# A change to a kernel

A Trainium2 kernel in raw Bass. Each change is traced through the code before it is run; then its result is given, and at the end why.

## The inputs

The reference program's inputs, by name, type and shape:

~~~text
x: float32 [16, 256, 128]
ctx_1024: float32 [16, 1601, 128]
L0_attn_Wqk: float32 [128, 256]
L0_attn_bqk: float32 [256]
L0_attn_Wv: float32 [128, 128]
L0_attn_bv: float32 [128]
L0_attn_Wn: float32 [128, 16]
L0_attn_bn: float32 [16]
L0_attn_Wo: float32 [128, 128]
L0_attn_bo: float32 [128]
L0_xattn_Wq: float32 [128, 128]
L0_xattn_Wk: float32 [128, 128]
L0_xattn_Wv: float32 [128, 128]
L0_xattn_Wo: float32 [128, 128]
L0_ffn_wqkv: float32 [2, 128, 1536]
L0_ffn_q_scale: float32 [2, 64]
L0_ffn_k_scale: float32 [2, 64]
L0_ffn_wo: float32 [2, 512, 128]
L0_ffn_ln_g: float32 [2, 128]
L0_ffn_ln_b: float32 [2, 128]
L0_ffn_w1: float32 [2, 128, 682]
L0_ffn_b1: float32 [2, 682]
L0_ffn_w2: float32 [2, 341, 128]
L0_ffn_b2: float32 [2, 128]
~~~

## The kernel

This version passes the check below. Parts that the changes do not touch are left out, as marked.

~~~python
from contextlib import ExitStack
import concourse.bass as bass
from concourse import mybir
from concourse.bass import ds
F32 = mybir.dt.float32
BF16 = mybir.dt.bfloat16
I32 = mybir.dt.int32
ALU = mybir.AluOpType
ACT = mybir.ActivationFunctionType
AX = mybir.AxisListType
P = 128
B, S, D = 16, 256, 128
T = B * S
H, HD = 16, 8
HG, HL = 4, 4
PARTS = 3
# ... lines 17 to 19 left out
CTX = 1601
ST = (CTX + P - 1) // P
CTXP = ST * P
KCH = CTXP // HG
VCH = [(0, 4), (4, 7), (7, 10), (10, 13)]
CH = 512
NCH = T // CH
FH, FD = 8, 64
# ... lines 28 to 31 left out
HC = (HID + P - 1) // P
# ... lines 33 to 35 left out
        self.eng, self.sem, self.per, self.base, self.n = eng, sem, per, 0, 0
    def turn(self, i):
        assert self.n in (0, self.per), (self.n, self.per)
        self.base, self.n = i * self.per, 0
# ... lines 40 to 43 left out
    def wait(self, n=None):
        self.eng.wait_ge(self.sem, self.base + (self.n if n is None else n))
def layer_norm(nc, tag, norms, src, dst, loads=(), zeros=(), gain=None, source=None,
# ... lines 47 to 51 left out
    with ExitStack() as ctx:
        sb = lambda name, shape, dt: ctx.enter_context(nc.sbuf_tensor(f"{tag}_{name}", shape, dt))
        ps = lambda name, shape: ctx.enter_context(nc.psum_tensor(f"{tag}_{name}", shape, F32))
        sem = lambda name: ctx.enter_context(nc.semaphore(f"{tag}_{name}"))
# ... lines 56 to 62 left out
        at = [slice(n * CH, (n + 1) * CH) for n in range(NCH)]
# ... lines 64 to 68 left out
        block = ctx.enter_context(nc.Block())
        if loads or source is not None:
            @block.sync
            def _(sp):
                if source is not None:
                    for n in range(NCH):
                        sp.dma_start(src[:, at[n]], source[:, at[n]]).then_inc(arrived[n], 16)
                for tile, dram in loads:
                    sp.dma_start(tile, dram).then_inc(landed, 16)
                if loads:
                    sp.wait_ge(landed, 16 * len(loads))
        if zeros:
            @block.gpsimd
            def _(pool):
                for n, ap in enumerate(zeros):
                    pool.memset(ap, 0.0).then_inc(cleared, 1)
                    pool.wait_ge(cleared, n + 1)
# ... lines 86 to 92 left out
            def project_out(n):
                oT, wo, _ = project
                if n >= 3:
                    pe.wait_ge(added, n - 2)
                pe.matmul(wide[n % 3][:, :], wo, oT[:, at[n]], start=True, stop=True).then_inc(out_ready, 1)
# ... lines 98 to 154 left out
            def add(n):
                dve.wait_ge(out_ready, n + 1)
                dve.scalar_tensor_tensor(src[:, at[n]], wide[n % 3][:, :], project[2], src[:, at[n]],
                                         ALU.add, ALU.add).then_inc(added, 1)
# ... lines 159 to 182 left out
        def _(act):
            def log(g):
                act.wait_ge(var_ready, base + 4 * g + 4)
                act.activation(rstd[g][:, :], var[g][:, :], ACT.Ln, bias=eps[:, 0:1]).then_inc(log_ready, 1)
            act.activation(early[:, :], eps[:, :], ACT.Ln)
            for g in range(NG):
                for n in range(4 * g, 4 * g + 4):
                    if n >= 4:
                        act.wait_ge(var_ready, base + n - 3)
                    act.wait_ge(centered, base + n + 1)
                    act.activation(square[n % 4][:, :], dst[:, at[n]], ACT.Square).then_inc(square_ready, 1)
                log(g)
                act.wait_ge(log_ready, run * NG + g + 1)
                act.activation(rstd[g][:, :], rstd[g][:, :], ACT.Exp, scale=-0.5).then_inc(guess_ready, 1)
                act.wait_ge(guess_ready, (run * NG + g) * 2 + 1)
                act.activation(rsquare[g][:, :], rstd[g][:, :], ACT.Square).then_inc(guess_ready, 1)
def retention(nc, zT, w, vb):
    CK = 64
    NB = 3
    with ExitStack() as ctx:
        sb = lambda name, shape, dt=F32: ctx.enter_context(nc.sbuf_tensor(f"r_{name}", shape, dt))
        ps = lambda name, shape: ctx.enter_context(nc.psum_tensor(f"r_{name}", shape, F32))
        sem = lambda name: ctx.enter_context(nc.semaphore(f"r_{name}"))
# ... lines 206 to 219 left out
        psk, pss = even[:, S:2 * S], odd[:, 0:3 * D].rearrange("p (c n) -> p c n", n=D)
# ... lines 221 to 223 left out
        kv_ready, v_set, scored, summed = sem("kv_ready"), sem("v_set"), sem("scored"), sem("summed")
        masked, state_ready, mixed, o_ready = sem("masked"), sem("state_ready"), sem("mixed"), sem("o_ready")
        block = ctx.enter_context(nc.Block())
        @block.tensor
        def _(pe):
            def project(n):
                u, at = n % NB, slice(n * S, (n + 1) * S)
# ... lines 231 to 241 left out
                for t in range(2):
                    ins = pe.matmul(pskv[:, t, :], zT[:, n * S + t * P:n * S + (t + 1) * P], w["wkv"][:, :],
                                    start=True, stop=True)
                ins.then_inc(kv_projected, 1)
            def score(n):
                u = n % NB
                pe.wait_ge(k_ready, n + 1)
                pe.wait_ge(qm_ready, HL * (n + 1))
                for t in range(2):
                    for e in range(2):
                        at = slice((2 * t + e) * CK, (2 * t + e + 1) * CK)
                        for g in range(HG):
                            ins = pe.matmul(sc[g][CK * e:CK * (e + 1), t, :, :], k32[u][32 * g:32 * g + 32, at],
                                            qm[u][32 * g:32 * g + 32, :, at], start=True, stop=True)
                ins.then_inc(scored, 1)
            def sum_states(n):
                x = kv[n % NB]
                pe.wait_ge(kv_ready, n + 1)
                if n >= 1:
                    pe.wait_ge(o_ready, 2 * n)
# ... lines 262 to 264 left out
                pe.matmul(pss[:, 0, :], x[0:CK, 0, 0:D], x[0:CK, 0, D:2 * D], start=True, stop=True).then_inc(summed, 1)
            def mix(n):
# ... lines 267 to 274 left out
                pe.wait_ge(v_set, HL * (n + 1))
                pe.wait_ge(masked, HG * (n + 1))
                for t in range(2):
                    for m in range(HL):
                        for e in range(2):
                            rows = slice(CK * e, CK * (e + 1))
                            for g in range(HG):
                                ins = pe.matmul(pso[e][32 * g:32 * g + 32, t * CK:(t + 1) * CK], vb[u][rows, t, g, m, :],
                                                pm[g][rows, t, m, :], start=False, stop=(m == HL - 1),
                                                skip_group_check=True)
                ins.then_inc(mixed, 1)
# ... lines 286 to 294 left out
        def _(act):
# ... lines 296 to 306 left out
            def take_out(n):
                act.wait_ge(mixed, n + 1)
                to = zT[:, n * S:(n + 1) * S].rearrange("p (t e q) -> p t e q", e=2, q=CK)
                for e in range(2):
                    act.activation(to[:, :, e, :], pso[e].rearrange("p (t q) -> p t q", q=CK), ACT.Copy).then_inc(o_ready, 1)
# ... lines 312 to 325 left out
        def _(dve):
            def tokens(n):
                dve.wait_ge(kv_projected, n + 1)
                dve.tensor_tensor(kv[n % NB][:, :, :], pskv[:, :, :],
                                  w["bkv"][:, :].unsqueeze(1).broadcast_to([P, 2, 2 * D]), ALU.add).then_inc(kv_ready, 1)
            def queries(n):
                dve.wait_ge(n_exp, n + 1)
                dve.scalar_tensor_tensor(q32[n % NB][:, :], psnq[:, 1, :], w["bq"][:, 0:1], inv_n[n % NB][:, :],
                                         ALU.add, ALU.mult).then_inc(q_ready, 1)
            def mask(n, g):
                if g == 0:
                    dve.wait_ge(scored, n + 1)
                rows = lambda x: x[:, :, :, :].rearrange("p t m q -> p (t m) q")
                dve.tensor_tensor(rows(pm[g]), rows(sc[g]), w["causal"][:, :].unsqueeze(1).broadcast_to([P, 2 * HL, CK]),
                                  ALU.mult).then_inc(masked, 1)
            def keep_states(n):
                dve.wait_ge(summed, n + 1)
                dve.tensor_tensor(state[:, :, :], pss, w["same_head"][:, :].unsqueeze(1).broadcast_to([P, 3, D]),
# ... lines 344 to 347 left out
            for n in range(B):
                mask(n, 0)
                keep_states(n)
                for g in range(1, HG):
                    mask(n, g)
                if n + 2 < B:
                    tokens(n + 2)
                    queries(n + 2)
        @block.gpsimd
        def _(pool):
            for n in range(B):
                u = n % NB
                pool.wait_ge(kv_ready, n + 1)
                if n >= NB:
                    pool.wait_ge(mixed, n - NB + 1)
                for m in range(HL):
                    pool.tensor_copy(vb[u][:, :, :, m, HD * m:HD * (m + 1)],
                                     kv[u][:, :, D:2 * D].rearrange("p t (g m d) -> p t g m d", g=HG, m=HL)[:, :, :, m, :]
                                     ).then_inc(v_set, 1)
# ... lines 367 to 405 stand in the diff
                body(2 * i + 1, 1, i)
                body(2 * i + 2, 0, i + 1)
            body(B - 1, 1, B // 2 - 1, last=True)
        @block.sync
# ... lines 410 to 436 stand in the diff
            sp.wait_ge(stacked[1], B // 2 * PACKED)
        @block.tensor
        def _(pe):
# ... lines 440 to 464 stand in the diff
                if not (isinstance(n, int) and n == 0 and p < 1):
                    pe.wait_ge(weighed, n * UNITS + (0, 1)[p] if p < 2 else n * UNITS + 2 * p - 1)
                for e in range(2):
# ... lines 468 to 475 stand in the diff
                if p == 0 and not (isinstance(n, int) and n == 0):
                    pe.wait_ge(o_ready, n)
                pe.wait_ge(weighed, n * UNITS + 2 * p + 2)
                for e in range(2):
                    u = 2 * p + e
                    g, j = divmod(u, ST)
                    if j == 0:
                        pe.wait_ge(v_set, n * HG + g + 1)
                    for r in range(HL):
                        ins = pe.matmul(acc[32 * r:32 * r + 32, 0:S], v[:, j, g, r, :],
                                        probs[SLOT[p]][r // 2][:, r % 2, e, :], start=(u == 0), stop=(u == UNITS - 1))
                ins.then_inc(mixed, 1)
# ... lines 488 to 520 stand in the diff
                    before = max((q for q in range(p) if SLOT[q] == SLOT[p]), default=None)
                    if before is None:
                        before = max(q for q in range(PAIRS) if SLOT[q] == SLOT[p]) - PAIRS
                    act.wait_ge(scored, n * PAIRS + p + 1)
# ... lines 525 to 563 stand in the diff
                dve.tensor_copy(v[:, :, g, :, HD * g:HD * (g + 1)],
                                vnext[:, :, lo:lo + HL * HD].rearrange("p j (h d) -> p j h d", h=HL)).then_inc(v_set, 1)
# ... lines 566 to 600 stand in the diff
    KEYS = [(0, P), (WINDOW, S)]
    NEWTON = 12
    QK = 2 * FH
    with ExitStack() as ctx:
        sb = lambda name, shape, dt=F32: ctx.enter_context(nc.sbuf_tensor(f"{tag}_{name}", shape, dt))
        ps = lambda name, shape: ctx.enter_context(nc.psum_tensor(f"{tag}_{name}", shape, F32))
        sem = lambda name: ctx.enter_context(nc.semaphore(f"{tag}_{name}"))
        hs, qz, prob = cleared
        tabA, tabB = sb("tabA", [P, 2, 2, FD]), sb("tabB", [P, 2, 2, FD])
        square = sb("square", [P, QK, FD])
        direct = [[sb(f"direct{u}{t}", [P, QK, FD]) for t in range(2)] for u in range(2)]
        raw = [sb(f"raw{t}", [P, QK, FD]) for t in range(2)]
        turned_half = [sb(f"turned_half{t}", [P, QK, FD]) for t in range(2)]
        sumsq, inv_norm = sb("sumsq", [P, 2, QK]), [sb(f"inv_norm{u}", [P, 2, QK]) for u in range(2)]
# ... lines 615 to 621 left out
        oT = sb("oT", [P, FH // 2, S])
# ... lines 623 to 626 left out
        pss = [ps(f"pss{r}", [P, CH]) for r in range(2)]
        pso = ps("pso", [P, FH // 2, S])
        ready, shifted, qk_projected, squared = sem("ready"), sem("shifted"), sem("qk_projected"), sem("squared")
        v_projected, v_ready, summed, raw_ready = sem("v_projected"), sem("v_ready"), sem("summed"), sem("raw_ready")
        straight, halved = sem("straight"), sem("halved")
        joined, newton, scaled = sem("joined"), sem("newton"), [sem(f"scaled{t}") for t in range(2)]
        flipped, placed, scored, masked = sem("flipped"), sem("placed"), sem("scored"), sem("masked")
        negated, exped, inverted, normed = sem("negated"), sem("exped"), sem("inverted"), sem("normed")
        turned, copied, valued, o_ready = sem("turned"), sem("copied"), sem("valued"), sem("o_ready")
        placed_k, out_ready, added = sem("placed_k"), sem("out_ready"), sem("added")
        block = ctx.enter_context(nc.Block())
        def exists(n):
            return not isinstance(n, int) or 0 <= n < B
        def at_least(eng, sem, value):
            if not isinstance(value, int) or value > 0:
                eng.wait_ge(sem, value)
        def turns(eng, body):
            for n in range(-2, 2):
                body(n, n % 2)
            with eng.Fori(1, B // 2 - 1) as i:
                for u in range(2):
                    body(2 * i + u, u)
            for n in range(B - 2, B + 1):
                body(n, n % 2)
# ... lines 651 to 667 left out
        def _(pool):
# ... lines 669 to 675 left out
            def join(n, u, t):
                if exists(n):
                    pool.wait_ge(halved, (2 * n + t) * 2 + 2)
                    pool.wait_ge(straight, 2 * n + t + 1)
                    pool.tensor_tensor(direct[u][t][:, :, :], direct[u][t][:, :, :], turned_half[t][:, :, :],
                                       ALU.add).then_inc(joined, 1)
# ... lines 682 to 688 left out
            def turn(n, u):
                for s in range(NSU):
                    if s == 3:
                        turn_halves(n + 2, 0)
                        join(n + 2, u, 0)
                        turn_halves(n + 2, 1)
                    if s == 4:
                        join(n + 2, u, 1)
                        scale_keys(n + 2, u, 0)
                        scale_keys(n + 2, u, 1)
# ... lines 699 to 701 left out
        def _(pe):
            def project_qk(n, u, t):
                if exists(n):
# ... lines 705 to 710 left out
                    for m in range(2):
                        ins = pe.matmul(psqk[:, m * FH:(m + 1) * FH, :], hs[u][:, t * P:(t + 1) * P],
                                        w["wqkv"][:, m * INNER:(m + 1) * INNER], start=True, stop=True)
                    ins.then_inc(qk_projected, 1)
# ... lines 715 to 722 left out
            def flip(n, u, t):
                if exists(n):
# ... lines 725 to 728 left out
                    for p in range(FH):
                        ins = pe.transpose(psqk[:, 2 * p:2 * p + 2, :].rearrange("p h d -> p (h d)"),
# ... lines 731 to 733 left out
            def score(n, u, s):
                if exists(n):
                    blk, heads = UNIT[s]
                    nh, lo, hi = keys_of(s)
                    if s == 0:
                        pe.wait_ge(placed, 4 * n + 4)
                        pe.wait_ge(placed_k, 2 * n + 2)
                    at_least(pe, masked, n * NSU + s - 1)
                    for m, h in enumerate(heads):
                        ins = pe.matmul(scores_of(pss[s % 2], s)[:, m, :], qz[u][:, h, blk * P:(blk + 1) * P],
                                        kT[u][:, h // 2, lo:hi], start=True, stop=True)
                    ins.then_inc(scored, 1)
            def turn_over(n, u, s):
                if exists(n):
                    pe.wait_ge(normed, n * NSU + s + 1)
                    at_least(pe, copied, n * NSU + s)
                    for m in range(CH // P):
                        ins = pe.transpose(pst[:, m * P:(m + 1) * P], prob[s][:, m * P:(m + 1) * P], w["identity"][:, :])
                    ins.then_inc(turned, 1)
            def value(n, u, s):
                if exists(n):
# ... lines 755 to 760 left out
                    for m, h in enumerate(heads):
                        for j in range(blk + 1):
                            at = (m * (blk + 1) + j) * P
# ... lines 764 to 767 left out
            def project_out(n):
                if exists(n):
                    pe.wait_ge(o_ready, 2 * n + 2)
                    pe.wait_ge(v_ready, 2 * n + 4 if exists(n + 1) else 2 * B)
                    for p in range(FH // 2):
                        ins = pe.matmul(psvy[:, 0:S], w["wo"][:, p, :], oT[:, p, :], start=(p == 0), stop=(p == FH // 2 - 1))
                    ins.then_inc(out_ready, 1)
            def turn(n, u):
                for s in range(NSU):
                    if s == 3:
                        project_out(n - 1)
                    if s == 5:
                        project_v(n + 1, 1 - u, 0)
                    score(*ahead(n, u, s, 3))
                    turn_over(*ahead(n, u, s, -1))
                    if s == 3:
                        project_qk(n + 2, u, 1)
                    value(*ahead(n, u, s, -2))
                    if s == 0:
                        flip(n + 1, 1 - u, 0)
                    if s == 1:
                        flip(n + 1, 1 - u, 1)
                    if s == 2:
                        project_qk(n + 2, u, 0)
                    if s == 5:
                        project_v(n + 1, 1 - u, 1)
# ... lines 794 to 865 left out
            def add(n):
                if exists(n):
                    dve.wait_ge(out_ready, n + 1)
                    at = ds(n * S, S)
                    dve.tensor_tensor(zT[:, at], psvy[:, 0:S], zT[:, at], ALU.add).then_inc(added, 1)
# ... lines 871 to 904 left out
        def _(act):
# ... lines 906 to 933 left out
            def exps(n, u, s):
# ... lines 935 to 938 left out
                for m, h in enumerate(heads):
                    ins = act.activation(probs_of(s)[:, m, :], scores_of(sim[r], s)[:, m, :], ACT.Exp,
# ... lines 941 to 947 left out
            def turn(n, u):
# ... lines 949 to 968 left out
def gated_unit(nc, tag, zT, hs, w, xT=None, out=None):
    with ExitStack() as ctx:
        sb = lambda name, shape, dt=F32: ctx.enter_context(nc.sbuf_tensor(f"{tag}_{name}", shape, dt))
        ps = lambda name, shape: ctx.enter_context(nc.psum_tensor(f"{tag}_{name}", shape, F32))
        sem = lambda name: ctx.enter_context(nc.semaphore(f"{tag}_{name}"))
# ... lines 974 to 978 left out
        affine, up, gelu_ready, gate_ready = sem("affine"), sem("up"), sem("gelu_ready"), sem("gate_ready")
        down, added = sem("down"), sem("added")
        summed, stored = (sem("summed"), sem("stored")) if out is not None else (None, None)
        block = ctx.enter_context(nc.Block())
        if out is not None:
            @block.sync
            def _(sp):
                for n in range(NCH):
                    sp.wait_ge(summed, n + 1)
                    sp.dma_start(out[:, n * CH:(n + 1) * CH], xT[:, n * CH:(n + 1) * CH]).then_inc(stored, 16)
                sp.wait_ge(stored, 16 * NCH)
# ... lines 990 to 996 left out
        def _(pe):
            def widen(n, c):
# ... lines 999 to 1002 left out
                for m, out in ((HC + c, psg[c]), (c, psa[c])):
                    ins = pe.matmul(out[:, :], w["w1"][:, m * P:(m + 1) * P], hs[:, ds(n * CH, CH)],
                                    start=True, stop=True)
                ins.then_inc(up, 1)
            def narrow(n, u):
# ... lines 1008 to 1010 left out
                for c in range(HC):
                    ins = pe.matmul(psy[:, :], w["w2"][:, c, :], gated[u][c][:, :], start=(c == 0), stop=(c == HC - 1))
                ins.then_inc(down, 1)
# ... lines 1014 to 1023 left out
        def _(act):
            with act.Fori(0, NCH) as n:
                for c in range(HC):
                    act.wait_ge(up, HC * n + c + 1)
                    act.activation(gelu[c][:, :], psg[c][:, :], ACT.Gelu,
                                   bias=w["b1"][:, HC + c:HC + c + 1]).then_inc(gelu_ready, 1)
        @block.vector
        def _(dve):
            def add(n):
                dve.wait_ge(down, n + 1)
                at = ds(n * CH, CH)
                dve.scalar_tensor_tensor(zT[:, at], psy[:, :], w["b2"][:, 0:1], zT[:, at],
                                         ALU.add, ALU.add).then_inc(added, 1)
                if out is not None:
                    dve.wait_ge(added, n + 1)
                    dve.tensor_tensor(xT[:, at], xT[:, at], zT[:, at], ALU.add).then_inc(summed, 1)
            def shift_by_bias(n):
                at = ds(n * CH, CH)
                dve.tensor_scalar(hs[:, at], hs[:, at], w["ln_b"][:, 0:1], None, ALU.add).then_inc(affine, 1)
            def chunk(n, u):
                for c in range(HC):
                    dve.wait_ge(gelu_ready, HC * n + c + 1)
                    dve.scalar_tensor_tensor(gated[u][c][:, :], psa[c][:, :], w["b1"][:, c:c + 1], gelu[c][:, :],
                                             ALU.add, ALU.mult).then_inc(gate_ready, 1)
                    if c == 0 and (not isinstance(n, int) or n > 0):
                        add(n - 1)
                    if c == 1 and (not isinstance(n, int) or n < NCH - 1):
# ... lines 1051 to 1053 left out
            add(NCH - 1)
def build(nc, a, out):
    with ExitStack() as ctx:
        sb = lambda name, shape, dt=F32: ctx.enter_context(nc.sbuf_tensor(name, shape, dt))
        xT = sb("xT", [P, T])
        zT = sb("zT", [P, T])
# ... lines 1060 to 1062 left out
        wo, bo = sb("r_wo", [P, D]), sb("r_bo", [P, 1])
        norms = {"ones_mean": ones_mean, "eps": eps, "pick": pick, "runs": 0, "sems": [
            ctx.enter_context(nc.semaphore(f"norm_{n}")) for n in (
# ... lines 1066 to 1068 left out
        with nc.Block() as block:
            @block.vector
            def _(dve):
                dve.memset(pick[:, :], 0.0).then_inc(made, 1)
                dve.wait_ge(made, 1)
                for c in range(4):
                    dve.memset(pick[32 * c:32 * c + 1, :], 1.0).then_inc(made, 1)
                dve.memset(ones_mean[:, :], 1.0 / D)
                dve.memset(eps[:, :], 1e-5).then_inc(made, 1)
                dve.wait_ge(made, 6)
        with ExitStack() as c1:
            w, loads = tiles_for(nc, c1, "w1", {
                "wq": (a["r_wq"], [P, D]), "wk": (a["r_wk"], [P, D]), "wn": (a["r_wn"], [P, D]),
                "wkv": (a["r_wkv"], [P, 2 * D]), "bq": (a["r_bq"], [P, 1]), "bk": (a["r_bk"], [P, 1]),
                "bn": (a["r_bn"], [P, 1]), "bkv": (a["r_bkv"], [P, 2 * D]), "causal": (a["causal"], [P, D // 2]),
                "same_head": (a["same_head"], [P, D]), "rowmask": (a["rowmask"], [P, HL])})
            vb = [c1.enter_context(nc.sbuf_tensor(f"vb{u}", [P, 2, HG, HL, 32], F32)) for u in range(3)]
            loads += [(wo[:, :], a["r_wo"]), (bo[:, :], a["r_bo"])]
            layer_norm(nc, "n1", norms, xT, zT, loads, [x[:, :, :, :, :] for x in vb], source=a["x"])
            retention(nc, zT, w, vb)
        with ExitStack() as c2:
            w, loads = tiles_for(nc, c2, "w2", {
# ... lines 1091 to 1099 stand in the diff
            for l in range(DEPTH):
                w, more = tiles_for(nc, c3, f"w3{l}", {
                    "wqkv": (a["f_wqkv"][l], [P, 3 * INNER]), "wo": (a["f_wo"][l], [P, FH // 2, D]),
                    "cosine": (a["cosine"], [P, 2, 2, FD]), "sine": (a["sine"], [P, 2, 2, FD]),
                    "scales": (a["f_scales"][l], [P, 2, FD]), "scales_turned": (a["f_scales_turned"][l], [P, 2, FD]),
                    "window": (a["window"], [P, 2, S]), "identity": (a["identity"], [P, P]),
                    "ln_g": (a["f_ln_g"][l], [P, 1]), "ln_b": (a["f_ln_b"][l], [P, 1]),
                    "w1": (a["f_w1"][l], [P, 2 * HC * P]), "b1": (a["f_b1"][l], [P, 2 * HC]),
                    "w2": (a["f_w2"][l], [P, HC, D]), "b2": (a["f_b2"][l], [P, 1])})
                ws.append(w)
                loads += more
            s3 = lambda name, shape: c3.enter_context(nc.sbuf_tensor(name, shape, F32))
            shifted = [s3(f"shifted{u}", [P, S]) for u in range(2)]
            qz = [s3(f"qz{u}", [P, FH, S]) for u in range(2)]
            prob = [s3(f"prob{s}", [P, CH]) for s in range(6)]
            hs = s3("hs", [P, T])
            layer_norm(nc, "n3", norms, xT, zT, loads,
                       [x[:, :, :] for x in qz] + [x[:, :] for x in (*prob, *shifted)])
            for l, w in enumerate(ws):
                local_attention(nc, f"l{l}", zT, w, (shifted, qz, prob))
                layer_norm(nc, f"m{l}", norms, hs, hs, gain=w["ln_g"][:, 0:1], shift_of=zT)
                if l + 1 < DEPTH:
                    gated_unit(nc, f"g{l}", zT, hs, w)
                else:
                    gated_unit(nc, f"g{l}", zT, hs, w, xT, out)
def tiles_for(nc, ctx, tag, table):
    tiles = {k: ctx.enter_context(nc.sbuf_tensor(f"{tag}_{k}", shape, F32)) for k, (_, shape) in table.items()}
    return tiles, [(tiles[k][tuple(slice(None) for _ in shape)], dram) for k, (dram, shape) in table.items()]
def layouts(x, ctx_1024, L0_attn_Wqk, L0_attn_bqk, L0_attn_Wv, L0_attn_bv, L0_attn_Wn, L0_attn_bn, L0_attn_Wo,
# ... lines 1129 to 1136 left out
    rows = np.array([(HL * g + r) * HD + d for r in range(HL) for d in range(HD) for g in range(HG)])
    context = np.zeros((B, D, CTXP), np.float32)
# ... lines 1139 to 1151 left out
    half = np.arange(0, FD, 2, dtype=np.float32)
# ... lines 1153 to 1160 left out
    tiles = lambda v: f(v.reshape(2, P, 2, FD).transpose(1, 0, 2, 3))
# ... lines 1162 to 1198 left out
~~~

## The check

Each version is built for the chip and then run in the instruction-level simulator with its race detector on. The run must end, and the outputs must be finite and agree with the reference within bounds. A version can fail by a data race, a semaphore race, a deadlock, NaN or inf, wrong values, a read of memory that it has not written, or a refusal by the build. The simulator fills memory that was never written with NaN and refuses most reads of bytes that still belong to an earlier tile.

## Change 1, to the kernel above

~~~diff
--- before.py
+++ after.py
@@ -367,39 +367,51 @@
 def cross_attention(nc, zT, xT, w, tiles, context):
     PAIRS = HG * ST // 2
     UNITS = HG * ST
-    PACKED = 2 * PARTS * HL * 16
+    KCUT, KN = CTXP // 8, 8
+    PACKED = 9 * 16
+    HALF = CTXP // 2
     SLOT = [p % 3 for p in range(18)] + [0, 1, 2, 3, 0, 1, 2, 3]
-    O_AT, K_AT, Q_AT, V_AT = 2, {4: 0, 6: 1, 8: 2, 10: 3}, 12, {14: 0, 16: 1, 18: 2, 20: 3}
-    assert len(SLOT) == PAIRS
+    PIECES = [("q", c) for c in range(2)] + [("k", c) for c in range(KN)] + [("v", j) for j in range(ST)]
+    OUT_AT = len(PIECES)
+    V0 = len(VCH)
+    assert len(SLOT) == PAIRS and OUT_AT + 2 < PAIRS
     with ExitStack() as ctx:
         sb = lambda name, shape, dt=F32: ctx.enter_context(nc.sbuf_tensor(f"x_{name}", shape, dt))
         ps = lambda name, shape: ctx.enter_context(nc.psum_tensor(f"x_{name}", shape, F32))
         sem = lambda name: ctx.enter_context(nc.semaphore(f"x_{name}"))
-        cT, v = tiles["cT"], tiles["v"]
-        kp, krest = sb("kp", [P, PARTS, CTXP], BF16), sb("krest", [P, KCH])
-        qp, qrest = sb("qp", [P, PARTS, S], BF16), sb("qrest", [P, S])
-        kx = [sb(f"kx{u}", [P, HG, CTXP], BF16) for u in range(2)]
-        qx = [sb(f"qx{u}", [P, HG, PARTS * S], BF16) for u in range(2)]
+        cT, v, kx, qx = tiles["cT"], tiles["v"], tiles["kx"], tiles["qx"]
+        kp, krest = sb("kp", [P, PARTS, CTXP], BF16), sb("krest", [P, KCUT])
+        qp, qrest = sb("qp", [P, PARTS, S], BF16), sb("qrest", [P, P])
         vnext = sb("vnext", [P, ST, D])
         probs = [[sb(f"probs{s}{y}", [P, 2, 2, S]) for y in range(2)] for s in range(4)]
-        oT = sb("oT", [P, S])
+        oT, zq = sb("oT", [P, S]), sb("zq", [P, S])
         pss = [ps(f"pss{b}", [P, 2, 2, S]) for b in range(3)]
         acc = ps("acc", [P, CH])
         psp = ps("psp", [P, CH])
         c_landed = [sem(f"c_landed{u}") for u in range(2)]
         stacked = [sem(f"stacked{u}") for u in range(2)]
+        first_projected, first_hi, first_rest = sem("first_projected"), sem("first_hi"), sem("first_rest")
+        first_mid, first_lo = sem("first_mid"), sem("first_lo")
         projected, freed = sem("projected"), sem("freed")
-        k_cut, q_cut, v_set, v_copied = sem("k_cut"), sem("q_cut"), sem("v_set"), sem("v_copied")
+        k_cut, q_cut, v_set, z_copied = sem("k_cut"), sem("q_cut"), sem("v_set"), sem("z_copied")
         scored, weighed, mixed, o_ready = sem("scored"), sem("weighed"), sem("mixed"), sem("o_ready")
         block = ctx.enter_context(nc.Block())
-        def o_use(n):
-            return 10 * n + 18 if not isinstance(n, int) or n < B - 1 else 10 * n + 9
-        def k_use(m, c):
-            return 10 * m - 1 + c if not isinstance(m, int) or m else c
-        def q_use(m):
-            return 10 * m + 3 if not isinstance(m, int) or m else 4
-        def v_use(m, c):
-            return 10 * m + 4 + c if not isinstance(m, int) or m else 5 + c
+        FIRST = [(pss[2][:, 0, 0, :], [qp[:, b, :] for b in range(PARTS)], probs[0][1], S)] + [
+            (pss[c // 2][:, c % 2, :, :].rearrange("p e l -> p (e l)")[:, 0:KCH],
+             [kp[:, b, c * KCH:(c + 1) * KCH] for b in range(PARTS)], probs[c][0], KCH) for c in range(HG)]
+        def rest_of(i):
+            _, _, tile, size = FIRST[i]
+            return tile[:, :, :, :].rearrange("p y e l -> p (y e l)")[:, 0:size]
+        def uses_before(n):
+            return V0 if isinstance(n, int) and n == 0 else V0 - 2 + (OUT_AT + 2) * n
+        def piece_use(n, kind, c):
+            return uses_before(n) + PIECES.index((kind, c))
+        def out_use(n, c):
+            if isinstance(n, int) and n >= B - 2:
+                return uses_before(B - 1) + 2 * (n - (B - 2)) + c
+            return uses_before(n + 1) + OUT_AT + c
+        def bank(n, h):
+            return h % 3
         def turns(eng, body):
             body(0, 0, 0)
             with eng.Fori(0, B // 2 - 1) as i:
@@ -410,27 +422,31 @@
         def _(sp):
             def load(m, par):
                 sp.dma_start(cT[par][:, :], context[m, :, :]).then_inc(c_landed[par], 16)
-            def stack(m, par):
-                sp.wait_ge(k_cut, 3 * HG * (m + 1))
-                for r in range(HL):
-                    for b in range(PARTS):
-                        to = 32 * r + HD * b
-                        sp.dma_start(kx[par][to:to + HD, :, :], kp[32 * r:32 * r + 32, b, :]).then_inc(stacked[par], 16)
-                sp.wait_ge(q_cut, 3 * (m + 1))
-                for r in range(HL):
-                    for b in range(PARTS):
-                        to = 32 * r + HD * b
-                        sp.dma_start(qx[par][to:to + HD, :, :],
-                                     qp[32 * r:32 * r + 32, :, :].rearrange("p a l -> p (a l)")).then_inc(stacked[par], 16)
+            def stack_queries(par):
+                for b in range(PARTS):
+                    sp.dma_start(qx[par][b:P:4, :, :],
+                                 qp[:, :, :].rearrange("p a l -> p (a l)")).then_inc(stacked[par], 16)
+            def stack_keys(par, half):
+                at = slice(half * HALF, (half + 1) * HALF)
+                for b in range(PARTS):
+                    sp.dma_start(kx[par][b:P:4, :, at], kp[:, b, at]).then_inc(stacked[par], 16)
             def turn(n, par):
                 sp.wait_ge(scored, n * PAIRS + 1)
-                stack(n + 1, 1 - par)
+                sp.wait_ge(q_cut, 6 * (n + 1))
+                stack_queries(1 - par)
+                for half in range(2):
+                    sp.wait_ge(k_cut, 3 * KN * n + (half + 1) * 3 * KN // 2)
+                    stack_keys(1 - par, half)
                 if n + 3 < B:
-                    sp.wait_ge(projected, v_use(n + 1, 3) + 1)
+                    sp.wait_ge(projected, piece_use(n, "v", ST - 1) + 1)
                     load(n + 3, 1 - par)
             load(1, 1)
-            stack(0, 0)
-            sp.wait_ge(projected, v_use(0, 3) + 1)
+            sp.wait_ge(first_lo, 1)
+            stack_queries(0)
+            for half in range(2):
+                sp.wait_ge(first_lo, 3 + 2 * half)
+                stack_keys(0, half)
+            sp.wait_ge(projected, V0)
             load(2, 0)
             for n in range(B - 1):
                 turn(n, n % 2)
@@ -440,25 +456,45 @@
             def begin(use):
                 if not (isinstance(use, int) and use == 0):
                     pe.wait_ge(freed, use)
-            def project_keys(m, par, half, c):
-                if c == 0 and not (isinstance(m, int) and m == 0):
+            def project_first():
+                pe.matmul(FIRST[0][0], w["wq"][:, :], zT[:, 0:S], start=True, stop=True).then_inc(first_projected, 1)
+                for c in range(HG):
+                    pe.matmul(FIRST[1 + c][0], w["wk"][:, :], cT[0][:, c * KCH:(c + 1) * KCH],
+                              start=True, stop=True).then_inc(first_projected, 1)
+                for c in range(V0):
+                    begin(c)
+                    for j in range(*VCH[c]):
+                        ins = pe.matmul(psp[:, (j - VCH[c][0]) * P:(j - VCH[c][0] + 1) * P],
+                                        cT[0][:, j * P:(j + 1) * P], w["wv"][:, :], start=True, stop=True)
+                    ins.then_inc(projected, 1)
+            def project_queries(n, c):
+                if c == 0:
+                    pe.wait_ge(z_copied, n + 1)
+                begin(piece_use(n, "q", c))
+                for r in range(HL):
+                    ins = pe.matmul(psp[32 * r:32 * r + 32, 0:P], w["wq"][:, 32 * r:32 * r + 32],
+                                    zq[:, c * P:(c + 1) * P], start=True, stop=True)
+                ins.then_inc(projected, 1)
+            def project_keys(n, par, half, c):
+                if c == 0:
                     pe.wait_ge(c_landed[par], (half + 1) * 16)
-                begin(k_use(m, c))
-                pe.matmul(psp[:, 0:KCH], w["wk"][:, :], cT[par][:, c * KCH:(c + 1) * KCH],
-                          start=True, stop=True).then_inc(projected, 1)
-            def project_queries(m):
-                begin(q_use(m))
-                pe.matmul(psp[:, 0:S], w["wq"][:, :], zT[:, ds(m * S, S)], start=True, stop=True).then_inc(projected, 1)
-            def project_values(m, par, c):
-                begin(v_use(m, c))
-                for j in range(*VCH[c]):
-                    ins = pe.matmul(psp[:, (j - VCH[c][0]) * P:(j - VCH[c][0] + 1) * P], cT[par][:, j * P:(j + 1) * P],
+                begin(piece_use(n, "k", c))
+                for r in range(HL):
+                    ins = pe.matmul(psp[32 * r:32 * r + 32, 0:KCUT], w["wk"][:, 32 * r:32 * r + 32],
+                                    cT[par][:, c * KCUT:(c + 1) * KCUT], start=True, stop=True)
+                ins.then_inc(projected, 1)
+            def project_values(n, par, j):
+                begin(piece_use(n, "v", j))
+                for r in range(HL):
+                    ins = pe.matmul(psp[32 * r:32 * r + 32, 0:D], cT[par][:, j * P + 32 * r:j * P + 32 * r + 32],
                                     w["wv"][:, :], start=True, stop=True)
                 ins.then_inc(projected, 1)
-            def project_out(n):
-                pe.wait_ge(o_ready, n + 1)
-                begin(o_use(n))
-                pe.matmul(psp[:, 0:S], w["wo"][:, :], oT[:, :], start=True, stop=True).then_inc(projected, 1)
+            def project_out(n, c):
+                begin(out_use(n, c))
+                for r in range(HL):
+                    ins = pe.matmul(psp[32 * r:32 * r + 32, 0:P], w["wo"][:, 32 * r:32 * r + 32],
+                                    oT[:, c * P:(c + 1) * P], start=True, stop=True)
+                ins.then_inc(projected, 1)
             def score(n, par, half, p):
                 if p == 0:
                     pe.wait_ge(stacked[par], (half + 1) * PACKED)
@@ -468,8 +504,8 @@
                     g, j = divmod(2 * p + e, ST)
                     for a in range(PARTS):
                         for r in range(HL):
-                            rows = slice(32 * r, 32 * r + PARTS * HD)
-                            ins = pe.matmul(pss[(2 * p + r // 2) % 3][:, r % 2, e, :], kx[par][rows, g, j * P:(j + 1) * P],
+                            rows = slice(32 * r, 32 * r + 32)
+                            ins = pe.matmul(pss[bank(n, 2 * p + r // 2)][:, r % 2, e, :], kx[par][rows, g, j * P:(j + 1) * P],
                                             qx[par][rows, g, a * S:(a + 1) * S], start=(a == 0), stop=(a == PARTS - 1))
                 ins.then_inc(scored, 1)
             def mix(n, p):
@@ -488,33 +524,48 @@
             def turn(n, par, half, last=False):
                 first = isinstance(n, int) and n == 0
                 for p in range(PAIRS):
-                    if p == 0 and not first:
-                        mix(n - 1, PAIRS - 1)
                     if p + 1 < PAIRS:
                         score(n, par, half, p + 1)
-                    if p == O_AT and not first:
-                        project_out(n - 1)
-                    if p in K_AT and not last:
-                        project_keys(n + 1, 1 - par, half, K_AT[p])
-                    if p == Q_AT and not last:
-                        project_queries(n + 1)
-                    if p in V_AT and not last:
-                        project_values(n + 1, 1 - par, V_AT[p])
+                    elif not last:
+                        score(n + 1, 1 - par, half + par, 0)
+                    if p < OUT_AT and not last:
+                        kind, c = PIECES[p]
+                        if kind == "q":
+                            project_queries(n, c)
+                        elif kind == "k":
+                            project_keys(n, 1 - par, half + par, c)
+                        else:
+                            project_values(n, 1 - par, c)
+                    if OUT_AT <= p < OUT_AT + 2 and not first:
+                        project_out(n - 1, p - OUT_AT)
                     if p > 0:
                         mix(n, p - 1)
-                    if p + 1 == PAIRS and not last:
-                        score(n + 1, 1 - par, half + par, 0)
-            for c in range(HG):
-                project_keys(0, 0, 0, c)
-            project_queries(0)
-            for c in range(HG):
-                project_values(0, 0, c)
+                    elif not first:
+                        mix(n - 1, PAIRS - 1)
+            project_first()
             score(0, 0, 0, 0)
             turns(pe, turn)
             mix(B - 1, PAIRS - 1)
-            project_out(B - 1)
+            pe.wait_ge(o_ready, B)
+            for c in range(2):
+                project_out(B - 1, c)
+        @block.gpsimd
+        def _(pool):
+            def turn(n, par, half, last=False):
+                if not last:
+                    if not (isinstance(n, int) and n == 0):
+                        pool.wait_ge(z_copied, n)
+                        pool.wait_ge(projected, piece_use(n - 1, "q", 1) + 1)
+                    pool.tensor_copy(zq[:, :], zT[:, ds((n + 1) * S, S)]).then_inc(z_copied, 1)
+            turns(pool, turn)
         @block.scalar
         def _(act):
+            def first_part(i):
+                act.wait_ge(first_projected, i + 1)
+                act.activation(FIRST[i][1][0], FIRST[i][0], ACT.Copy).then_inc(first_hi, 1)
+            def second_part(i):
+                act.wait_ge(first_rest, i + 1)
+                act.activation(FIRST[i][1][1], rest_of(i), ACT.Copy).then_inc(first_mid, 1)
             def turn(n, par, half, last=False):
                 first = isinstance(n, int) and n == 0
                 for p in range(PAIRS):
@@ -525,39 +576,50 @@
                     if not (first and before < 0):
                         act.wait_ge(mixed, n * PAIRS + before + 1)
                     for y in range(2):
-                        act.activation(probs[SLOT[p]][y][:, :, :, :], pss[(2 * p + y) % 3][:, :, :, :], ACT.Sigmoid,
+                        act.activation(probs[SLOT[p]][y][:, :, :, :], pss[bank(n, 2 * p + y)][:, :, :, :], ACT.Sigmoid,
                                        scale=HD ** -0.5).then_inc(weighed, 1)
+            first_part(0)
+            for i in range(1, len(FIRST)):
+                first_part(i)
+                second_part(i - 1)
+            second_part(len(FIRST) - 1)
             turns(act, turn)
         @block.vector
         def _(dve):
-            def cut_keys(m, c):
-                at = slice(c * KCH, (c + 1) * KCH)
-                use, done = k_use(m, c), (m * HG + c) * 3
+            def rest_part(i):
+                dve.wait_ge(first_hi, i + 1)
+                dve.tensor_tensor(rest_of(i), FIRST[i][0], FIRST[i][1][0], ALU.subtract).then_inc(first_rest, 1)
+            def last_part(i):
+                dve.wait_ge(first_mid, i + 1)
+                dve.tensor_tensor(FIRST[i][1][2], rest_of(i), FIRST[i][1][1], ALU.subtract).then_inc(first_lo, 1)
+            def cut_keys(n, c):
+                at = slice(c * KCUT, (c + 1) * KCUT)
+                use, done = piece_use(n, "k", c), (n * KN + c) * 3
                 dve.wait_ge(projected, use + 1)
-                dve.tensor_copy(kp[:, 0, at], psp[:, 0:KCH]).then_inc(k_cut, 1)
+                dve.tensor_copy(kp[:, 0, at], psp[:, 0:KCUT]).then_inc(k_cut, 1)
                 dve.wait_ge(k_cut, done + 1)
-                dve.tensor_tensor(krest[:, :], psp[:, 0:KCH], kp[:, 0, at], ALU.subtract).then_inc(freed, 1)
+                dve.tensor_tensor(krest[:, :], psp[:, 0:KCUT], kp[:, 0, at], ALU.subtract).then_inc(freed, 1)
                 dve.wait_ge(freed, use + 1)
                 dve.tensor_copy(kp[:, 1, at], krest[:, :]).then_inc(k_cut, 1)
                 dve.wait_ge(k_cut, done + 2)
                 dve.tensor_tensor(kp[:, 2, at], krest[:, :], kp[:, 1, at], ALU.subtract).then_inc(k_cut, 1)
-            def cut_queries(m):
-                use, done = q_use(m), m * 3
+            def cut_queries(n, c):
+                at = slice(c * P, (c + 1) * P)
+                use, done = piece_use(n, "q", c), (n * 2 + c) * 3
                 dve.wait_ge(projected, use + 1)
-                dve.tensor_copy(qp[:, 0, :], psp[:, 0:S]).then_inc(q_cut, 1)
+                dve.tensor_copy(qp[:, 0, at], psp[:, 0:P]).then_inc(q_cut, 1)
                 dve.wait_ge(q_cut, done + 1)
-                dve.tensor_tensor(qrest[:, :], psp[:, 0:S], qp[:, 0, :], ALU.subtract).then_inc(freed, 1)
+                dve.tensor_tensor(qrest[:, :], psp[:, 0:P], qp[:, 0, at], ALU.subtract).then_inc(freed, 1)
                 dve.wait_ge(freed, use + 1)
-                dve.tensor_copy(qp[:, 1, :], qrest[:, :]).then_inc(q_cut, 1)
+                dve.tensor_copy(qp[:, 1, at], qrest[:, :]).then_inc(q_cut, 1)
                 dve.wait_ge(q_cut, done + 2)
-                dve.tensor_tensor(qp[:, 2, :], qrest[:, :], qp[:, 1, :], ALU.subtract).then_inc(q_cut, 1)
-            def copy_values(m, c):
-                a, b = VCH[c]
-                dve.wait_ge(projected, v_use(m, c) + 1)
+                dve.tensor_tensor(qp[:, 2, at], qrest[:, :], qp[:, 1, at], ALU.subtract).then_inc(q_cut, 1)
+            def copy_values(use, a, b):
+                dve.wait_ge(projected, use + 1)
                 dve.tensor_copy(vnext[:, a:b, :],
                                 psp[:, 0:(b - a) * P].rearrange("p (t n) -> p t n", n=P)).then_inc(freed, 1)
-            def set_values(n, g):
-                dve.wait_ge(freed, v_use(n, 3) + 1)
+            def set_values(n, g, copied):
+                dve.wait_ge(freed, copied)
                 if not (isinstance(n, int) and n == 0):
                     dve.wait_ge(mixed, (n - 1) * PAIRS + ((g + 1) * ST + 1) // 2)
                 lo = g * HL * HD
@@ -566,35 +628,44 @@
             def take_out(n):
                 dve.wait_ge(mixed, (n + 1) * PAIRS)
                 dve.tensor_copy(oT[:, :], acc[:, 0:S]).then_inc(o_ready, 1)
-            def add(n):
-                dve.wait_ge(projected, o_use(n) + 1)
-                at = ds(n * S, S)
-                dve.tensor_tensor(xT[:, at], psp[:, 0:S], xT[:, at], ALU.add).then_inc(freed, 1)
+            def add(n, c):
+                dve.wait_ge(projected, out_use(n, c) + 1)
+                at = ds(n * S + c * P, P)
+                dve.tensor_tensor(xT[:, at], psp[:, 0:P], xT[:, at], ALU.add).then_inc(freed, 1)
             def turn(n, par, half, last=False):
                 first = isinstance(n, int) and n == 0
+                if not last:
+                    dve.wait_ge(stacked[par], (half + 1) * PACKED)
+                    cut_queries(n, 0)
                 if not first:
                     take_out(n - 1)
-                    set_values(n, 3)
-                    add(n - 1)
                 if not last:
-                    dve.wait_ge(stacked[par], (half + 1) * PACKED)
-                    for c in range(HG):
-                        cut_keys(n + 1, c)
-                    cut_queries(n + 1)
-                    for c in range(HG):
-                        copy_values(n + 1, c)
+                    cut_queries(n, 1)
+                if not first:
+                    set_values(n, HG - 1, piece_use(n - 1, "v", ST - 1) + 1)
+                if not last:
+                    for c in range(KN):
+                        cut_keys(n, c)
+                    for j in range(ST):
+                        copy_values(piece_use(n, "v", j), j, j + 1)
                     for g in range(HG - 1):
-                        set_values(n + 1, g)
-            for c in range(HG):
-                cut_keys(0, c)
-            cut_queries(0)
-            for c in range(HG):
-                copy_values(0, c)
+                        set_values(n + 1, g, piece_use(n, "v", ST - 1) + 1)
+                if not first:
+                    for c in range(2):
+                        add(n - 1, c)
+            rest_part(0)
+            for i in range(1, len(FIRST)):
+                rest_part(i)
+                last_part(i - 1)
+            last_part(len(FIRST) - 1)
+            for c in range(V0):
+                copy_values(c, *VCH[c])
             for g in range(HG):
-                set_values(0, g)
+                set_values(0, g, V0)
             turns(dve, turn)
             take_out(B - 1)
-            add(B - 1)
+            for c in range(2):
+                add(B - 1, c)
 def local_attention(nc, tag, zT, w, cleared):
     NSU = 6
     UNIT = [(0, (0, 1, 2, 3)), (0, (4, 5, 6, 7)), (1, (0, 1)), (1, (2, 3)), (1, (4, 5)), (1, (6, 7))]
@@ -1091,9 +1162,11 @@
                 "wq": (a["x_wq"], [P, D]), "wk": (a["x_wk"], [P, D]), "wv": (a["x_wv"], [P, D]),
                 "wo": (a["x_wo"], [P, D])})
             s2 = lambda name, shape, dt=F32: c2.enter_context(nc.sbuf_tensor(f"x_{name}", shape, dt))
-            tiles = {"cT": [s2(f"cT{u}", [P, CTXP]) for u in range(2)], "v": s2("v", [P, ST, HG, HL, 32])}
+            tiles = {"cT": [s2(f"cT{u}", [P, CTXP]) for u in range(2)], "v": s2("v", [P, ST, HG, HL, 32]),
+                     "kx": [s2(f"kx{u}", [P, HG, CTXP], BF16) for u in range(2)],
+                     "qx": [s2(f"qx{u}", [P, HG, PARTS * S], BF16) for u in range(2)]}
             loads.append((tiles["cT"][0][:, :], a["context"][0, :, :]))
-            layer_norm(nc, "n2", norms, xT, zT, loads, [tiles["v"][:, :, :, :, :]], project=(zT, wo[:, :], bo[:, 0:1]))
+            layer_norm(nc, "n2", norms, xT, zT, loads, [tiles["v"][:, :, :, :, :], *(x[:, :, :] for x in (*tiles["kx"], *tiles["qx"]))], project=(zT, wo[:, :], bo[:, 0:1]))
             cross_attention(nc, zT, xT, w, tiles, a["context"])
         with ExitStack() as c3:
             ws, loads = [], []
~~~

### Trace

1. Hunks in order.
   - Constants: `KCUT` = 1664/8 = 208, `KN` = 8, `PACKED` = 144, `HALF` = 832, `PIECES`, `OUT_AT` = 2+8+13 = 23, `V0` = 4.
   - Tiles: `kx`, `qx` come from the caller; `zq` is new; `krest`, `qrest` shrink; `first_*` and `z_copied` semaphores are new; use numbers are redefined.
   - Sync queue: `stack_queries`, `stack_keys` with partition step 4, waits on `q_cut`, `k_cut`, `first_lo`, `projected`.
   - Tensor queue: `project_first`, pieces cut into 32-column matmuls, a new turn order.
   - Pool copies `zT` to `zq`. Scalar and Vector gain the first-cut pipeline. Vector's turn is reordered.
   - Caller: zeroing of `kx`, `qx` added to the layer norm.

2. Use numbers. `uses_before(0)` = 4, `uses_before(1)` = 2+25 = 27, `uses_before(2)` = 52. Turn 0 has 23 pieces and no output: 4+23 = 27. Turn 1 has 23 pieces and 2 outputs: 27+25 = 52. `out_use(0, 0)` = 27+23 = 50, matching `p` = 23 of turn 1. At the end, `out_use(14, 0)` = `uses_before(15)` = 377 and `out_use(15, 0)` = 379. The counts agree with the issue order on the Tensor and Vector queues.

3. First cut. Is a PSUM bank shared while cutting? `pss[2][:, 0, 0, :]` is one bank; key chunk `c` uses `pss[c // 2][:, c % 2]`, 416 fp32 in a bank of 512. So the five chunks lie in five banks. Scalar reads a chunk and raises `first_hi`; Vector reads the same bank only after `dve.wait_ge(first_hi, i + 1)`. The rest goes to `probs[c][0]` or `probs[0][1]`, 1024 wide, all distinct. `score(0, 0, 0, 0)` waits `stacked[0] >= 144`, whose last DMAs follow `first_lo >= 5`, so the banks and `probs` are free by then.

4. Stacking. `qx[par][b:P:4, :, :]` names 32 partitions of 4x768 elements, and the source is 128x768; the counts match. Source partition 32r+4d+g lands at partition 32r+4d+b, group g, consistent with the `rows` order (r, d, g). Row b = 3 is read by `rows = slice(32 * r, 32 * r + 32)`; who writes it? The `zeros` list passed to `layer_norm` now holds both `kx` and both `qx`, each cleared whole with `pool.memset(ap, 0.0)`. Nine DMAs of 16 give 144. `HALF` = 832 is four cuts of 208, and the waits 24n+12 and 24n+24 match three increments per cut.

5. Overwriting `kx`, `qx`: the sync turn waits `scored >= 26n+1`, so every score of turn n-1, which used the other parity, is complete. Overwriting `kp`, `qp`: Vector waits `stacked[par]` before `cut_queries(n, 0)`. Both are ordered.

6. Score banks: 2p and 2p+1 mod 3. For `p` = 1 banks 2 and 0 need only half 0, which is the wait `n * UNITS + 1`. For `p` = 2 banks 1 and 2 need three halves, which is the wait of 3. For the moved `score(n + 1, ..., 0)` the wait is all 52 of turn n. Can that stall before `mix(n, 24)`? Scalar's `p` = 25 uses slot 3, whose previous holder is 21, and `mix(n, 21)` was issued at `p` = 22; `p` = 24 needs mix 20. It does not stall. Next turn, `p` = 0 needs mix 22 of the earlier turn, already issued.

7. `mix(n, 0)` waits `o_ready >= n`. Vector takes out after `cut_queries(n, 0)`, and that needs only the piece issued at `p` = 0. `mix(n-1, 25)` is issued at `p` = 0, before `mix(n, 0)` at `p` = 1. This closes.

8. Context arrivals. `load(m, par)` raises `c_landed[par]` by 16. Batch 0 does not go through `load`: it is `loads.append((tiles["cT"][0][:, :], a["context"][0, :, :]))`, and the layer norm's loop increments `landed`. So `c_landed[0]` receives 16 for batch 2, 32 after batch 4; `c_landed[1]` receives 16 for batch 1, 32 after batch 3.

9. Which value does the Tensor queue wait for? The old call was `project_keys(n + 1, 1 - par, half, K_AT[p])`; the new one is `project_keys(n, 1 - par, half + par, c)`, with `pe.wait_ge(c_landed[par], (half + 1) * 16)` at `c` = 0.
   - Turn 0: par 0, half 0; it waits `c_landed[1] >= 16`, met by `load(1, 1)`.
   - Turn 1: `body(2 * i + 1, 1, i)` with i = 0 gives par 1, half 0. The call passes par 0, half 1, so it waits `c_landed[0] >= 32`. Only batch 2 is needed, and the old value was 16.

   The `half + par` form suits `stacked[0]`, which does count batch 0, but not `c_landed[0]`.

10. Can the second 16 on `c_landed[0]` arrive anyway? The prologue issues `load(1, 1)` and `load(2, 0)`. Sync turn 0 issues `load(3, 1)`. Sync turn 1 issues `load(4, 0)`, but only after `sp.wait_ge(projected, piece_use(n + 1, "v", ST - 1) + 1)` in the old manner; that reading needs correcting.

11. Correction: the new line is `piece_use(n, "v", ST - 1) + 1`. For n = 1 it is 27+22+1 = 50 on `projected`. By the blocked wait at `p` = 2 of turn 1, `projected` stands at 27 plus two query pieces, 29. The remaining pieces come behind the blocked wait on the same Tensor queue. Sync turn 1 is held even earlier: its `k_cut >= 24+12` needs keys of turn 1, which the Tensor queue has not projected. So `load(4, 0)` waits for the Tensor engine and the Tensor engine waits for `load(4, 0)`. No other printed line increments `c_landed[0]`.

12. Could something fail before turn 1? Pool writes `zq` for batch 1 at turn 0 with no earlier reader, and from n = 1 waits for the previous query projection. `cT[0]` is reloaded by `load(2, 0)` only after `projected >= 4`, behind all first reads in Tensor order. `psp` reuse is gated by `begin`. `vnext` is written and read on Vector alone. New space in the norm is about 39 KB per partition; the norm's own tiles are left out, so no total can be formed. Column outputs start at 0/32/64/96, legal for TensorE.

13. Weighing. The cycle of steps 9 to 11 is independent of timing: in turn 1 the Tensor queue asks for 32 where at most 16 can ever arrive. No earlier race or unwritten read appears in the printed lines; a space refusal is only a remote possibility. The forecast is that the run stops in the second turn of the cross attention with Tensor, Sync and the engines behind them waiting for ever.

Verdict before the run: it deadlocks (chance of passing: 3 in 100).

### Result

The version failed with a data race.

~~~text
RaceCondition: Single-core race (core 0)
READ(x_zq) without proper synchronization with prior op WRITE(x_zq) which is Pool instruction #78, but this READ is only synchronized with Pool instructions through #77.
Prior Instruction I-7236 :  PL TensorCopy out=[dt.float32@x_zq_set:[[256, 128], [1, 256]]] in=[dt.float32@zT_set:R[Pool_tmp_7243][[4096, 128], [1, 256]]]  update:S[x_z_copied]++1
Current Instruction I-2963 :  PE Matmult wait:S[x_freed]>=4 out=[dt.float32@x_psp_set:[[512, 32], [1, 128]]] in=[dt.float32@x_zq_set:[[256, 128], [1, 128]], dt.float32@w2_wq_set:[[128, 128], [1, 32]]] start_tensor_calc=True stop_tensor_calc=True tile_size=(128, 32) tile_position=(0, 0) 
~~~

## Trying a fix

The Pool write #78 takes its source at `R[Pool_tmp_7243]`, so it comes from the loop; the Tensor read waits `S[x_freed]>=4`, the first query piece of turn 0. For loop turn 1 the changed Pool line calls `piece_use(n - 1, "q", 1) + 1`. There `n - 1` is an expression, so `uses_before` misses its integer-zero branch and gives 2 instead of 4. The wait is `projected >= 4`, met by the four value chunks; 6 is needed. Pool then writes batch 2 over `zq` before batch 1's queries are read. The repair needs a count linear from turn 0: `q_cut` reaches `6 * n` only after both query pieces were projected. `set_values` has the same slip (25 for 27); `uses_before(n)` mends it. Steps 9 to 11 found a separate deadlock, still present: `c_landed` needs `half`.

~~~diff
--- before.py
+++ after.py
@@ -534,5 +534,5 @@
                             project_queries(n, c)
                         elif kind == "k":
-                            project_keys(n, 1 - par, half + par, c)
+                            project_keys(n, 1 - par, half, c)
                         else:
                             project_values(n, 1 - par, c)
@@ -556,5 +556,5 @@
                     if not (isinstance(n, int) and n == 0):
                         pool.wait_ge(z_copied, n)
-                        pool.wait_ge(projected, piece_use(n - 1, "q", 1) + 1)
+                        pool.wait_ge(q_cut, 6 * n)
                     pool.tensor_copy(zq[:, :], zT[:, ds((n + 1) * S, S)]).then_inc(z_copied, 1)
             turns(pool, turn)
@@ -643,5 +643,5 @@
                     cut_queries(n, 1)
                 if not first:
-                    set_values(n, HG - 1, piece_use(n - 1, "v", ST - 1) + 1)
+                    set_values(n, HG - 1, uses_before(n))
                 if not last:
                     for c in range(KN):
~~~

Each `cut_queries` raises `q_cut` by three after waiting for its projection, so `6 * n` orders Pool's write behind both reads of `zq`. The next increment needs the new `zq`, so it follows Pool's wait. Turn 1 now asks `c_landed[0]` for 16, supplied by batch 2. `uses_before(n)` counts only uses already freed by Vector. The risk is a further fault in later turns that the race hid; no tile grows. Chance of passing: 82 in 100.

The patched version passed the check.

The run confirms that the three edits together pass the check; the patched version was not run on a chip. The patch cures the race in `zq`. Waiting on `q_cut` also holds Pool's copy behind Vector's cuts, so the possible overlap of that copy with the cuts is given up. The edits to `project_keys` and `set_values` were not tested alone. `uses_before` itself still misses the zero case for an expression. A count linear from turn 0 is one repair and not the only one: a wait on `projected` with a value that is right at the first trip (at least 6) would also order the copy behind both reads.

## Why change 1 failed

The rule is in the code: `uses_before` returns `V0` only for a Python int 0, and its other form, `V0 - 2 + (OUT_AT + 2) * n`, does not agree with it at 0. The `Fori` body `body(2 * i + 1, 1, i)` reaches that value through `n - 1` without the special case. Before the change the query matmul read `zT` itself, so there was no `zq` to overwrite.

A chip would be harmed: the Trainium skill's architecture page says engines run in parallel and synchronize only through semaphores, so batch 1's queries could be built from batch 2's tokens.

The trace in hindsight. Step 12 went wrong: "from n = 1 waits for the previous query projection". The value of that wait was never computed. Step 2 evaluated `uses_before` with plain ints only, although `isinstance(n, int)` and the `Fori` body were printed. Step 13's "No earlier race" falls with it, and so does its forecast of how the run ends.

Step 12 also closed `vnext` as "written and read on Vector alone". The Trainium skill's Vector page says program order alone does not make a same-engine read-after-write safe. Here the low count in `set_values` did no harm: turn 0's `set_values(n + 1, g, ...)`, with int n = 0, had already waited for 27.

The deadlock of steps 9 to 11 stands in the code, but it lies in turn 1, after the race over turn 0's read. The patched version does not have it, since it passes `half`. The deadlock itself was not run.

To carry over. When a semaphore count has an `isinstance(n, int) and n == 0` case, find every call whose argument can be 0 as a register expression, such as `n - 1` at the first trip here. The special case is not taken there, so the general form must itself give a count that is enough at 0, unless the call is changed to another count or an earlier wait of the same engine already covers it.
